# A change to a kernel

A Trainium2 kernel in Tile for eight cores. Each change is traced through the code before it is run; then its result is given, and at the end why.

## The inputs

From the reference program:

~~~python
kernel_name = 'mk_macaron_d1_jaxref_r4_709d52'
~~~

The reference program's inputs, by name, type and shape, before any split over the cores:

~~~text
L0_attn_hidden_states: bfloat16 [1, 2048, 512]
L0_attn_Wq: bfloat16 [512, 768]
L0_attn_Wk: bfloat16 [512, 768]
L0_attn_Wv: bfloat16 [512, 768]
L0_attn_Wa: bfloat16 [512, 6]
L0_attn_Wb: bfloat16 [512, 6]
L0_attn_Wg: bfloat16 [512, 768]
L0_attn_Wo: bfloat16 [768, 512]
L0_attn_conv_q: bfloat16 [768, 4]
L0_attn_conv_k: bfloat16 [768, 4]
L0_attn_conv_v: bfloat16 [768, 4]
L0_attn_rms_w: bfloat16 [128]
L0_ffn_gate_w: bfloat16 [8, 512]
L0_ffn_gate_b: bfloat16 [8]
L0_ffn_bias: bfloat16 [8]
L0_ffn_w1: bfloat16 [8, 352, 512]
L0_ffn_b1: bfloat16 [8, 352]
L0_ffn_w2: bfloat16 [8, 512, 352]
L0_ffn_b2: bfloat16 [8, 512]
~~~

## The kernel

This version passes the check below.

~~~python
import math
from contextlib import ExitStack
import ml_dtypes
import numpy as np
import concourse.bass as bass
from concourse import mybir
from concourse.libnrt import PhysicalAddress
from concourse.replica_groups import get_dma_mask_from_physical, logical_to_physical_core_id
FP32 = mybir.dt.float32
BF16 = mybir.dt.bfloat16
U32 = mybir.dt.uint32
ACT = mybir.ActivationFunctionType
ALU = mybir.AluOpType
ENG = mybir.EngineType
NC = 8
T = 256
D = 512
E = 8
H = 352
EH = E * H
NJ = EH // 128
NB = NJ // 2
W1P = ((0, 3), (3, 7), (7, 11))
W2P = ((0, 6), (6, 11))
MAGIC = 12582912.0
EPS = 1e-5
MESH = ("core_a", "core_b", "hbm")
def input_shard_spec():
    return {
        "L0_attn_hidden_states": (None, MESH, None),
        "L0_ffn_w1": ("hbm", None, ("core_a", "core_b")),
        "L0_ffn_w2": ("hbm", ("core_a", "core_b"), None),
    }
def _consts():
    bf = ml_dtypes.bfloat16
    sel = np.zeros((128, 3, 2, 128), np.float32)
    for i in range(3):
        for h in range(2):
            cols = slice(64 * h, 64 * h + 64)
            sel[2 * i + h, i, 0, cols] = 1.0
            sel[32 + 2 * i + h, i, 0, cols] = 1.0
            sel[64 + 2 * i + h, i, 1, cols] = 1.0
    selE = np.zeros((8, 2, 128), np.float32)
    for e in range(E):
        selE[e, e // 4, 32 * (e % 4) : 32 * (e % 4) + 32] = 1.0
    cf = np.zeros((128, 144), np.float32)
    cf[:, 0:128] = np.eye(128)
    pp = np.arange(128) % 64
    inv = (1.0 / 10000.0 ** ((2.0 * pp).astype(np.float32) / np.float32(128))).astype(np.float32)
    cf[:, 128] = (inv.astype(np.float64) / (2 * math.pi)).astype(np.float32)
    cf[:, 129] = math.pi / 2
    cf[:, 130] = EPS
    cf[:, 131] = -0.5
    cf[:, 136:144] = np.arange(8)
    carry = np.zeros((NC, 128, 16), np.float32)
    halo = np.zeros((NC, 24, 3), np.float32)
    for r in range(NC):
        carry[r, :, 0:r] = 1.0
        carry[r, :, 8 + r : 16] = 1.0
        if r > 0:
            for i in range(3):
                halo[r, (r - 1) * 3 + i, i] = 1.0
    idb = np.zeros((128, 258), np.float32)
    idb[:, 0:128] = np.eye(128)
    idb[:, 128:256] = -np.eye(128)
    idb[0:64, 256] = 1.0
    idb[64:128, 257] = 1.0
    return idb.astype(bf), sel.astype(bf), selE.astype(bf), cf, carry, halo.astype(bf)
def kernel(tc, ins, outs):
    nc = tc.nc
    g = lambda n: ins["L0_" + n]
    x_d = g("attn_hidden_states")
    out = outs[0]
    id_np, sel_np, selE_np, cf_np, carry_np, halo_np = _consts()
    id_d = nc.inline_tensor(id_np, name="id_tab")
    sel_d = nc.inline_tensor(sel_np, name="sel_tab")
    selE_d = nc.inline_tensor(selE_np, name="selE_tab")
    cf_d = nc.inline_tensor(cf_np, name="cf_tab")
    carry_d = nc.inline_tensor(carry_np, name="carry_tab")
    halo_d = nc.inline_tensor(halo_np, name="halo_tab")
    with ExitStack() as es:
        cst = es.enter_context(tc.tile_pool(name="cst", bufs=1))
        wp = es.enter_context(tc.tile_pool(name="wp", bufs=1))
        act = es.enter_context(tc.tile_pool(name="act", bufs=1))
        wk = es.enter_context(tc.tile_pool(name="wk", bufs=2))
        ps = es.enter_context(tc.tile_pool(name="ps", bufs=4, space=bass.MemoryType.PSUM))
        pst = es.enter_context(tc.tile_pool(name="pst", bufs=2, space=bass.MemoryType.PSUM))
        psy = es.enter_context(tc.tile_pool(name="psy", bufs=1, space=bass.MemoryType.PSUM))
        wes = ExitStack()
        raww = wes.enter_context(tc.tile_pool(name="raww", bufs=1))
        w1T = [wp.tile([128, 8, b - a, 128], BF16, name=f"w1T{a}") for a, b in W1P]
        w2T = [wp.tile([128, 8, b - a, 128], BF16, name=f"w2T{a}") for a, b in W2P]
        hbuf = cst.tile([24, D], BF16, name="hbuf")
        cbuf = cst.tile([128, 8, 9], FP32, name="cbuf")
        every = act.tile([128, 7, 2, D], BF16, name="every")
        cce = ExitStack()
        cc = cce.enter_context(
            tc.collective(replica_groups=[list(range(8))], shared_outs=[t[:] for t in w1T + w2T] + [hbuf[:], cbuf[:]], sems=7)
        )
        s_w1, s_w2, s_halo, s_carry = cc.sems[0:3], cc.sems[3:5], cc.sems[5], cc.sems[6]
        es.enter_context(tc.manual_schedule(engines={ENG.PE, ENG.Pool, ENG.DVE, ENG.Activation}))
        x0 = act.tile([128, 2, D], BF16, name="x0")
        xv = x_d[0].rearrange("(t p) d -> p t d", p=128)
        w1o = raww.tile([128, NB, 128], BF16, name="w1o")
        w1v = g("ffn_w1")[:, :, :].rearrange("e h d -> (e h) d").rearrange("(p j) d -> p j d", j=NB)
        idt = cst.tile([128, 258], BF16, name="idt")
        ident = idt[:, 0:128]
        nident = idt[:, 128:256]
        blk2 = idt[:, 256:258]
        w2o = raww.tile([128, 4, H], BF16, name="w2o")
        gw_n = cst.tile([8, D], BF16, name="gw_n")
        gb = cst.tile([128, 2, 8], BF16, name="gb")
        b1n = cst.tile([128, 2, NB], BF16, name="b1n")
        b2 = cst.tile([128, D], BF16, name="b2")
        cf = cst.tile([128, 144], FP32, name="cf")
        selE = cst.tile([128, 2, 128], BF16, name="selE")
        cmz = cst.tile([128, 2, 128], BF16, name="cmz")
        wz = cst.tile([128, 512], BF16, name="wz")
        nc.vector.memset(wz[:], 1.0)
        nc.vector.memset(cmz[:], 0.0)
        nc.vector.memset(selE[:], 0.0)
        nc.sync.dma_start(out=idt[:, 0:128], in_=id_d[:, 0:128])
        nc.scalar.dma_start(out=w1o[:, 0:3], in_=w1v[:, 0:3])
        nc.sync.dma_start(out=x0[:, 0], in_=xv[:, 0])
        nc.scalar.dma_start(out=x0[:, 1], in_=xv[:, 1])
        nc.sync.dma_start(out=w1o[:, 3:11], in_=w1v[:, 3:11])
        nc.scalar.dma_start(out=w2o[:], in_=g("ffn_w2")[:, :, :].rearrange("e p h -> p e h"))
        nhalf = cst.tile([128, 1], FP32, name="nhalf")
        nc.gpsimd.memset(nhalf[:], -0.5)
        nc.gpsimd.memset(b2[:], 0.0)
        nc.sync.dma_start(out=gw_n[:], in_=g("ffn_gate_w")[:, :])
        nc.sync.dma_start(out=gb[:, 0], in_=g("ffn_gate_b")[:].rearrange("(o e) -> o e", o=1).to_broadcast([128, 8]))
        nc.sync.dma_start(out=gb[:, 1], in_=g("ffn_bias")[:].rearrange("(o e) -> o e", o=1).to_broadcast([128, 8]))
        nc.sync.dma_start(out=cf[:], in_=cf_d[:, :])
        nc.sync.dma_start(out=b1n[:], in_=g("ffn_b1")[:, :].flatten().rearrange("(h p j) -> p h j", h=2, j=NB))
        nc.sync.dma_start(out=selE[0:8], in_=selE_d[:, :, :])
        nc.sync.dma_start(out=b2[0:8], in_=g("ffn_b2")[:, :])
        wab = cst.tile([128, 2, 4, 6], BF16, name="wab")
        cw = cst.tile([128, 3, 3, 2, 4], BF16, name="cw")
        rw = cst.tile([128, 2], BF16, name="rw")
        hsel = cst.tile([24, 3], BF16, name="hsel")
        cmask = cst.tile([128, 16], FP32, name="cmask")
        sel = cst.tile([128, 3, 2, 128], BF16, name="sel")
        for i, n in enumerate(("q", "k", "v")):
            nc.sync.dma_start(
                out=cw[:, i], in_=g("attn_conv_" + n)[:, :].rearrange("(i p e) k -> p i e k", i=3, p=128)
            )
        for i, n in enumerate(("Wa", "Wb")):
            nc.sync.dma_start(out=wab[:, i], in_=g("attn_" + n)[:, :].rearrange("(k p) c -> p k c", p=128))
        for b in range(2):
            nc.sync.dma_start(out=rw[64 * b : 64 * b + 64], in_=g("attn_rms_w")[:].rearrange("(p e) -> p e", e=2))
        nc.sync.dma_start(out=sel[:], in_=sel_d[:, :, :, :])
        nc.sync.dma_start(out=idt[:, 128:258], in_=id_d[:, 128:258])
        pid = nc.sync.partition_id()
        nc.sync.dma_start(out=hsel[:], in_=halo_d[bass.ds(pid, 1), :, :].rearrange("o p k -> p (o k)"))
        nc.sync.dma_start(out=cmask[:], in_=carry_d[bass.ds(pid, 1), :, :].rearrange("o p k -> p (o k)"))
        dum = cst.tile([8, 4], BF16, name="dum")
        nc.scalar.activation(dum[:, 0:1], wz[0:8, 0:1], ACT.Silu)
        class LN:
            def __init__(self, xin):
                self.xin = xin
            def stats(self):
                st = wk.tile([128, 6], FP32, tag="st", name="st")
                nc.vector.bn_stats(st[:], self.xin)
                self.mv = wk.tile([128, 2], FP32, tag="mv", name="mv")
                nc.vector.bn_aggr(self.mv[:], st[:])
                ve = wk.tile([128, 1], FP32, tag="ve", name="ve")
                nc.vector.tensor_scalar_add(ve[:], self.mv[:, 1:2], EPS)
                self.rs = wk.tile([128, 1], FP32, tag="rs", name="rs")
                nc.gpsimd.tensor_tensor(out=self.rs[:], in0=ve[:], in1=nhalf[:], op=ALU.pow)
            def apply_act(self, xn):
                nb = wk.tile([128, 1], FP32, tag="nb", name="nb")
                nm = wk.tile([128, 1], FP32, tag="nm", name="nm")
                nc.vector.tensor_scalar(out=nm[:], in0=self.mv[:, 0:1], scalar1=-1.0, scalar2=None, op0=ALU.mult)
                nc.gpsimd.tensor_mul(nb[:], nm[:], self.rs[:])
                nc.scalar.activation(xn, self.xin, ACT.Identity, scale=self.rs[:, 0:1], bias=nb[:, 0:1])
            def apply(self, xn):
                nc.vector.tensor_scalar(
                    out=xn, in0=self.xin, scalar1=self.mv[:, 0:1], scalar2=self.rs[:, 0:1], op0=ALU.subtract, op1=ALU.mult
                )
        def split_hl(y, hi, lo):
            nc.scalar.copy(hi, y)
            nc.vector.tensor_sub(lo, y, hi)
        def transpose_tile(xn, dst):
            p = pst.tile([128, 1024], BF16, tag="pt", name="pt")
            for k in range(4):
                nc.tensor.transpose(p[:, k * 128 : (k + 1) * 128], xn[:, k * 128 : (k + 1) * 128], ident)
            nc.vector.tensor_copy(out=dst, in_=p[:, 0:512].rearrange("p (k t) -> p k t", k=4))
        w1s = [raww.tile([128, b - a, 128], BF16, name=f"w1s{a}") for a, b in W1P]
        w2s = [raww.tile([128, b - a, 128], BF16, name=f"w2s{a}") for a, b in W2P]
        w2of = w2o[:].rearrange("p e h -> p (e h)")
        def share(src, own, pieces, n, eng, dst, sem):
            lo, hi = pieces[n]
            p = pst.tile([128, 1024], BF16, tag="pt", name="pt")
            for j in range(lo, hi):
                nc.tensor.transpose(p[:, (j - lo) * 128 : (j - lo + 1) * 128], src(j), ident)
            eng(own[n][:], p[:, 0 : 128 * (hi - lo)].rearrange("p (j d) -> p j d", d=128))
            inc = cc.remote_dma_broadcast_einops(dst[n][:], own[n][:], remote_sem=sem[n], repeat="R p j f -> S p R j f")
            cc.wait_inc(sem[n], inc, acquire=[dst[n][:]])
        def share_w1(n, eng):
            share(lambda j: w1o[:, j], w1s, W1P, n, eng, w1T, s_w1)
        def share_w2(n, eng):
            share(lambda j: w2of[:, j::NB], w2s, W2P, n, eng, w2T, s_w2)
        def w1block(n, k):
            j, half = n // 2, n % 2
            for t, (a, b) in zip(w1T, W1P):
                if a <= j < b:
                    return t[:, 2 * k + half, j - a]
        def w2block(n, q):
            j, half = n // 2, n % 2
            for t, (a, b) in zip(w2T, W2P):
                if a <= j < b:
                    return t[:].rearrange("p (q h) j d -> p q h j d", h=2)[:, q, half, j - a]
        gwT = cst.tile([128, 4, 8], BF16, name="gwT")
        b1T = cst.tile([128, 2, NB], FP32, name="b1T")
        def prep_small():
            p_ = pst.tile([128, 1024], BF16, tag="pt", name="pt")
            for k in range(4):
                nc.tensor.transpose(p_[:, k * 8 : k * 8 + 8], gw_n[:, k * 128 : (k + 1) * 128], ident[0:8, 0:8])
            nc.vector.tensor_copy(out=gwT[:].rearrange("p k e -> p (k e)"), in_=p_[:, 0:32])
        class Gate:
            def scores(self, xnT):
                sc = ps.tile([128, 2, 8], FP32, tag="ps", name="sc")
                for t in range(2):
                    for k in range(4):
                        nc.tensor.matmul(
                            sc[:, t], lhsT=xnT[:, k, t * 128 : (t + 1) * 128], rhs=gwT[:, k], start=(k == 0), stop=(k == 3)
                        )
                self.sc = sc
            def pick(self):
                s = wk.tile([128, 2, 8], FP32, tag="s", name="s")
                nc.vector.tensor_add(s[:], self.sc[:], gsum[:].unsqueeze(1).to_broadcast([128, 2, 8]))
                m8 = wk.tile([128, 2, 8], FP32, tag="m8", name="m8")
                i8 = wk.tile([128, 2, 8], U32, tag="i8", name="i8")
                for t in range(2):
                    nc.vector.max(m8[:, t], s[:, t])
                dd = wk.tile([128, 2, 1], FP32, tag="dd", name="dd")
                nc.vector.tensor_sub(dd[:], m8[:, :, 0:1], m8[:, :, 1:2])
                self.th = wk.tile([128, 2, 1], FP32, tag="th", name="th")
                nc.scalar.activation(self.th[:], dd[:], ACT.Tanh, scale=0.5)
                for t in range(2):
                    nc.vector.max_index(i8[:, t], m8[:, t], s[:, t])
                self.i8 = i8
            def onehot(self):
                idf = wk.tile([128, 2, 2], FP32, tag="idf", name="idf")
                nc.vector.tensor_copy(out=idf[:], in_=self.i8[:, :, 0:2])
                self.eq = wk.tile([128, 2, 2, 8], FP32, tag="eq", name="eq")
                nc.vector.tensor_tensor(
                    out=self.eq[:],
                    in0=cf[:, 136:144].unsqueeze(1).unsqueeze(1).to_broadcast([128, 2, 2, 8]),
                    in1=idf[:].unsqueeze(3).to_broadcast([128, 2, 2, 8]),
                    op=ALU.is_equal,
                )
                self.gg = wk.tile([128, 2, 2], FP32, tag="gg", name="gg")
                for u, v in ((0, 0.25), (1, -0.25)):
                    nc.vector.tensor_scalar(
                        out=self.gg[:, :, u : u + 1], in0=self.th[:], scalar1=v, scalar2=0.25, op0=ALU.mult, op1=ALU.add
                    )
            def weigh(self):
                em = wk.tile([128, 2, 2, 8], FP32, tag="em", name="em")
                nc.vector.tensor_mul(em[:], self.eq[:], self.gg[:].unsqueeze(3).to_broadcast([128, 2, 2, 8]))
                nc.vector.tensor_add(cmz[:, :, 0:8], em[:, :, 0], em[:, :, 1])
            def comb(self):
                self.combT = wk.tile([128, T], BF16, tag="combT", name="combT")
                p = ps.tile([128, 1024], BF16, tag="ps", name="pc")
                for t in range(2):
                    nc.tensor.transpose(p[:, t * 128 : (t + 1) * 128], cmz[:, t], ident)
                nc.vector.tensor_copy(out=self.combT[:], in_=p[:, 0:256])
                self.cbt = act.tile([128, 2, T], BF16, tag="cbt", name="cbt")
            def bcast(self):
                p = ps.tile([128, 2, T], FP32, tag="ps", name="pb")
                for u in range(2):
                    nc.tensor.matmul(p[:, u], lhsT=selE[:, u], rhs=self.combT[:], start=True, stop=True)
                nc.vector.tensor_copy(out=self.cbt[:], in_=p[:])
        def scale_h(h, cbt, j):
            nc.vector.tensor_mul(h[:, 2 * j : 2 * j + 2], h[:, 2 * j : 2 * j + 2], cbt[:])
        phs = {}
        def up_mm(j, xnT, s=slice(0, T)):
            if j not in phs:
                phs[j] = ps.tile([128, 2, T], FP32, tag="ps", name="ph")
            for u in range(2):
                for k in range(4):
                    nc.tensor.matmul(
                        phs[j][:, u, s], lhsT=w1block(2 * j + u, k), rhs=xnT[:, k, s], start=(k == 0), stop=(k == 3)
                    )
        def up_act(j, h):
            p = phs.pop(j)
            for u in range(2):
                nc.scalar.activation(h[:, 2 * j + u], p[:, u], ACT.Silu, bias=b1T[:, u, j : j + 1])
        def down(t, h, y, lo, hi):
            for n in range(lo, hi):
                nc.tensor.matmul(
                    y[:], lhsT=h[:, n, t * 128 : (t + 1) * 128], rhs=w2block(n, slice(0, 4)), start=False, stop=(n == NJ - 1)
                )
        def ytile(t, combT, res):
            y = psy.tile([128, D], FP32, tag=f"y{t}", name=f"y{t}")
            nc.tensor.matmul(y[:], lhsT=combT[:, t * 128 : (t + 1) * 128], rhs=b2[:], start=True, stop=False)
            for r in res:
                nc.tensor.matmul(y[:], lhsT=ident, rhs=r, start=False, stop=False)
            return y
        def warm(n):
            p = pst.tile([128, 512], FP32, tag="pt", name="pwarm")
            for _ in range(n):
                nc.tensor.matmul(p[:], lhsT=wz[:, 0:128], rhs=wz[:], start=True, stop=True)
        def send(oc, n, t, c):
            for arm in tc.SwitchCoreId([ENG.Pool], n=256):
                rank = arm.logical % 8
                peers = [logical_to_physical_core_id(arm.logical - rank + r, arm.node_id_4) for r in range(8)]
                masks = [get_dma_mask_from_physical(q, peers[0]) for q in peers]
                if rank == 0:
                    oc.wait_entry_barrier(synchronizes=[every[:, :, t, c]])
                    oc.wait_inc(oc.sems[n], sum(bin(m).count("1") for m in masks[1:]), acquire=[every[:, :, t, c]])
                    continue
                dst = PhysicalAddress.from_phys(peers[0], node_id=arm.node_id_4)
                oc.remote_dma(
                    every[:, rank - 1, t, c],
                    x3[:, t, c],
                    remote_sem=oc.sems[n],
                    pid=dst.pnc,
                    routing_id=dst.rid,
                    dma_engine_mask=masks[rank],
                )
        xnT = act.tile([128, 4, T], BF16, tag="xnT", name="xnT")
        xn = [wk.tile([128, D], BF16, tag="xn", name="xn") for t in range(2)]
        h = act.tile([128, NJ, T], BF16, tag="h", name="h")
        gt = Gate()
        done = 0
        ln = [LN(x0[:, t]) for t in range(2)]
        warm(4)
        share_w1(0, lambda o, i: nc.vector.tensor_copy(out=o, in_=i))
        ln[0].stats()
        share_w1(1, nc.scalar.copy)
        ln[1].stats()
        share_w1(2, nc.scalar.copy)
        ln[0].apply(xn[0][:])
        ln[1].apply(xn[1][:])
        warm(2)
        transpose_tile(xn[0], xnT[:, :, 0:128])
        transpose_tile(xn[1], xnT[:, :, 128:256])
        warm(1)
        up_mm(0, xnT)
        share_w2(0, nc.scalar.copy)
        prep_small()
        share_w2(1, nc.scalar.copy)
        nc.vector.tensor_copy(out=b1T[:], in_=b1n[:])
        up_act(0, h)
        gsum = cst.tile([128, 8], FP32, name="gsum")
        nc.vector.tensor_add(gsum[:], gb[:, 0], gb[:, 1])
        def ldw(nm):
            t = wp.tile([128, 4, 768], BF16, name=nm)
            nc.gpsimd.dma_start(out=t[:], in_=g("attn_" + nm)[:, :].rearrange("(k p) c -> p k c", p=128))
            return t
        wk_, wq, wv, wg = ldw("Wk"), ldw("Wq"), ldw("Wv"), ldw("Wg")
        wo = wp.tile([128, 3, 2, D], BF16, name="wo")
        nc.gpsimd.dma_start(out=wo[:], in_=g("attn_Wo")[:, :].rearrange("(i p e) n -> p i e n", i=3, p=128))
        nc.gpsimd.memset(every[:], 0.0)
        for j in range(1, NB):
            up_mm(j, xnT)
            up_act(j, h)
            if j == 1:
                gt.scores(xnT)
                gt.pick()
                gt.onehot()
                gt.weigh()
            if j == 4:
                gt.comb()
            if j == 5:
                gt.bcast()
            if j >= 6:
                for _ in range(2):
                    if done < j:
                        scale_h(h, gt.cbt, done)
                        done += 1
        while done < NB:
            scale_h(h, gt.cbt, done)
            done += 1
        cwf = cst.tile([128, 12, 4], FP32, name="cwf")
        cwv = cwf[:].rearrange("p (i c) k -> p i c k", c=4)
        nc.gpsimd.tensor_copy(out=cwv[:, :, 0], in_=cw[:, 1, :, 0])
        nc.gpsimd.tensor_scalar(out=cwv[:, :, 1], in0=cw[:, 0, :, 0], scalar1=-1.0, scalar2=None, op0=ALU.mult)
        nc.gpsimd.tensor_copy(out=cwv[:, :, 2:4], in_=cw[:, 2])
        diag = wp.tile([128, 12, 4, 128], BF16, name="diag")
        nc.gpsimd.affine_select(
            out=diag[:].rearrange("p c k m -> p (c k) m"),
            in_=cwf[:].rearrange("p c k -> p (c k)").unsqueeze(2).to_broadcast([128, 48, 128]),
            pattern=[[0, 48], [-1, 128]],
            compare_op=ALU.is_equal,
            fill=0.0,
            base=0,
            channel_multiplier=1,
        )
        wabx = cst.tile([128, 4, 128], BF16, name="wabx")
        nc.gpsimd.memset(wabx[:], 0.0)
        nc.gpsimd.tensor_copy(out=wabx[:, :, 0:6], in_=wab[:, 0])
        nc.gpsimd.tensor_copy(out=wabx[:, :, 32:38], in_=wab[:, 0])
        nc.gpsimd.tensor_copy(out=wabx[:, :, 64:70], in_=wab[:, 1])
        zer = cst.tile([64, T], BF16, name="zer")
        nc.gpsimd.memset(zer[:], 0.0)
        cmT = cst.tile([128, T], BF16, name="cmT")
        nc.gpsimd.memset(cmT[:], 0.0)
        ca = cst.tile([128, 6, 9], FP32, name="ca")
        cd = cst.tile([128, 6, 9], FP32, name="cd")
        nc.gpsimd.memset(ca[:], 0.0)
        nc.gpsimd.memset(cd[:], 0.0)
        rwf = cst.tile([128, 2], FP32, name="rwf")
        nc.gpsimd.tensor_copy(out=rwf[:], in_=rw[:])
        wes.close()
        att = es.enter_context(tc.tile_pool(name="att", bufs=1, reuse_waits="tile"))
        xT = att.tile([128, 4, T + 3], BF16, name="xT")
        xn2 = att.tile([128, 2, D], BF16, name="xn2")
        x1h = act.tile([128, 2, D], BF16, name="x1h")
        x1l = act.tile([128, 2, D], BF16, name="x1l")
        y1 = ytile(1, gt.combT, [x0[:, 1]])
        y0 = ytile(0, gt.combT, [x0[:, 0]])
        down(1, h, y1, 0, NJ)
        ln = LN(y1[:])
        ln.stats()
        ln.apply_act(xn2[:, 1])
        inc = cc.remote_dma_broadcast_einops(
            hbuf[:], xn2[125:128, 1], remote_sem=s_halo, repeat="R p f -> S (R p) f"
        )
        cc.wait_inc(s_halo, inc, acquire=[hbuf[:]])
        down(0, h, y0, 0, 16)
        transpose_tile(xn2[:, 1], xT[:, :, 3 + 128 : 3 + 256])
        split_hl(y1[:], x1h[:, 1], x1l[:, 1])
        down(0, h, y0, 16, NJ)
        ln = LN(y0[:])
        ln.stats()
        split_hl(y0[:], x1h[:, 0], x1l[:, 0])
        ln.apply_act(xn2[:, 0])
        raw = att.tile([128, 12, T + 3], BF16, name="raw")
        srcs = [c for i in range(3) for c in ((wk_, 256 * i), (wq, 256 * i), (wv, 256 * i), (wv, 256 * i + 1))]
        def proj(grp, lo, hi, eng):
            p = ps.tile([128, 512], FP32, tag="ps", name="pr")
            n = hi - lo
            pv = p[:, 0 : 3 * n].rearrange("p (c n) -> p c n", c=3)
            for u in range(3):
                w, off = srcs[3 * grp + u]
                end = 256 * (off // 256 + 1)
                for k in range(4):
                    nc.tensor.matmul(pv[:, u], lhsT=w[:, k, off:end:2], rhs=xT[:, k, lo:hi], start=(k == 0), stop=(k == 3))
            dst = raw[:, 3 * grp : 3 * grp + 3, lo:hi]
            if eng == "act":
                nc.scalar.copy(dst, pv)
            else:
                nc.vector.tensor_copy(out=dst, in_=pv)
        sg = att.tile([128, 3, 2, T], BF16, name="sg")
        def gate(i, t):
            s = slice(128 * t, 128 * t + 128)
            p = ps.tile([128, 2, 128], FP32, tag="ps", name="pg")
            for e in range(2):
                for k in range(4):
                    nc.tensor.matmul(
                        p[:, e],
                        lhsT=wg[:, k, 256 * i + e : 256 * (i + 1) : 2],
                        rhs=xT[:, k, 3 + 128 * t : 131 + 128 * t],
                        start=(k == 0),
                        stop=(k == 3),
                    )
            nc.scalar.activation(sg[:, i, :, s], p[:], ACT.Silu)
        for grp in range(4):
            proj(grp, 131, 259, "dve")
        p = ps.tile([128, 4, 4], FP32, tag="ps", name="phl")
        for k in range(4):
            nc.tensor.matmul(p[:, k, 0:3], lhsT=hbuf[:, k * 128 : (k + 1) * 128], rhs=hsel[:], start=True, stop=True)
        nc.vector.tensor_copy(out=xT[:, :, 0:3], in_=p[:, :, 0:3])
        transpose_tile(xn2[:, 0], xT[:, :, 3:131])
        gate(0, 1)
        csb = att.tile([128, 3, 2, T], BF16, name="csb")
        pk = att.tile([128, 9], FP32, name="pk")
        rs_ = {}
        hh = act.tile([128, NJ * T], BF16, tag="h", name="hh")
        mm = hh[:, 0 : 12 * T].rearrange("p (m i e t) -> p m i e t", m=2, i=3, e=2)
        loc = att.tile([128, 3, 2, T], FP32, name="loc")
        vv = att.tile([128, 3, 2, T], BF16, name="vv")
        def conv(c, p, start, stop):
            for k in range(4):
                nc.tensor.matmul(
                    p, lhsT=diag[:, c, k], rhs=raw[:, c, k : k + T], start=start and k == 0, stop=stop and k == 3
                )
        def angle(i):
            p = ps.tile([128, 512], FP32, tag="ps", name="pd")
            conv(4 * i, p[:, 0:T], True, False)
            conv(4 * i + 1, p[:, 0:T], False, True)
            u = wk.tile([128, T], FP32, tag="u", bufs=3, name="u")
            nc.scalar.activation(u[:], p[:, 0:T], ACT.Copy, scale=cf[:, 128:129])
            return u
        def reduce_angle(i, u):
            kk = wk.tile([128, T], FP32, tag="kk", name="kk")
            nc.vector.tensor_scalar_add(kk[:], u[:], MAGIC)
            r = wk.tile([128, T], FP32, tag="r", bufs=3, name="r")
            nc.vector.scalar_tensor_tensor(
                out=r[:], in0=kk[:], scalar=MAGIC, in1=u[:], op0=ALU.subtract, op1=ALU.subtract
            )
            rs_[i] = r
        def trig(i):
            r = rs_[i]
            ra = wk.tile([128, T], FP32, tag="ra", name="ra")
            nc.scalar.activation(ra[:], r[:], ACT.Abs)
            nc.scalar.activation(csb[:, i, 1], r[:], ACT.Sin, scale=-2 * math.pi)
            nc.scalar.activation(csb[:, i, 0], ra[:], ACT.Sin, scale=-2 * math.pi, bias=cf[:, 129:130])
        def vconv(i):
            p = ps.tile([128, 2, T], FP32, tag="ps", name="pv")
            for e in range(2):
                conv(4 * i + 2 + e, p[:, e], True, True)
            return p
        def mix(i):
            for m in range(2):
                nc.vector.tensor_mul(mm[:, m, i], vv[:, i], csb[:, i, m].unsqueeze(1).to_broadcast([128, 2, T]))
        def write(i):
            p = ps.tile([128, 2, T], FP32, tag="ps", name="pw")
            nc.tensor.matmul(p[:, 0], lhsT=ident, rhs=mm[:, 0, i, 0], start=True, stop=False)
            nc.tensor.matmul(p[:, 0], lhsT=nident, rhs=mm[:, 1, i, 1], start=False, stop=True)
            nc.tensor.matmul(p[:, 1], lhsT=ident, rhs=mm[:, 0, i, 1], start=True, stop=False)
            nc.tensor.matmul(p[:, 1], lhsT=ident, rhs=mm[:, 1, i, 0], start=False, stop=True)
            return p
        def scan(i, p, a):
            for e in range(2):
                nc.vector.tensor_tensor_scan(loc[:, i, e], a[:, 0], p[:, e], initial=0.0, op0=ALU.mult, op1=ALU.add)
        def decay(i, tag):
            p = psy.tile([128, 2, T], FP32, tag=tag, name="pdc")
            nc.tensor.matmul(p[:, 0], lhsT=sel[:, i, 0], rhs=abT[:], start=True, stop=True)
            nc.tensor.matmul(p[:, 1], lhsT=sel[:, i, 1], rhs=abT[:], start=True, stop=True)
            be = wk.tile([128, T], BF16, tag="be", bufs=3, name="be")
            nc.scalar.copy(be[:], p[:, 1])
            a = wk.tile([128, 1, T], FP32, tag="alS", bufs=3, name="alS")
            nc.scalar.copy(a[:, 0], p[:, 0])
            return a, be
        def strength(i, p, be):
            nc.vector.tensor_mul(vv[:, i], p[:], be[:].unsqueeze(1).to_broadcast([128, 2, T]))
        for e in range(2):
            nc.vector.tensor_scalar(out=wo[:, :, e], in0=wo[:, :, e], scalar1=rwf[:, e : e + 1], scalar2=None, op0=ALU.mult)
        proj(0, 0, 131, "act")
        pab = ps.tile([128, T], FP32, tag="ps", name="pab")
        for k in range(4):
            nc.tensor.matmul(pab[:], lhsT=wabx[:, k], rhs=xT[:, k, 3:], start=(k == 0), stop=(k == 3))
        th = att.tile([128, T], FP32, name="tha")
        nc.scalar.activation(th[:], pab[:], ACT.Tanh, scale=0.5)
        proj(1, 0, 131, "act")
        al32 = att.tile([128, T], FP32, name="al32")
        nc.vector.tensor_scalar(out=al32[:], in0=th[:], scalar1=0.5, scalar2=0.5, op0=ALU.mult, op1=ALU.add)
        abT = att.tile([128, T], BF16, name="abT")
        nc.vector.tensor_copy(out=abT[:], in_=al32[:])
        nc.vector.tensor_sub(abT[32:64], al32[32:64], abT[32:64])
        cum32 = att.tile([64, T], FP32, name="cum32")
        nc.vector.tensor_tensor_scan(cum32[:], al32[0:64], zer[:], initial=1.0, op0=ALU.mult, op1=ALU.add)
        u0 = angle(0)
        proj(2, 0, 131, "act")
        d0, be0 = decay(0, "y1")
        reduce_angle(0, u0)
        trig(0)
        nc.vector.tensor_copy(out=cmT[0:64], in_=cum32[:])
        nc.gpsimd.tensor_sub(cmT[32:64], cum32[32:64], cmT[32:64])
        v0 = vconv(0)
        u1 = angle(1)
        strength(0, v0, be0)
        mix(0)
        proj(3, 0, 131, "act")
        reduce_angle(1, u1)
        gate(1, 1)
        w0 = write(0)
        trig(1)
        d1, be1 = decay(1, "y0")
        scan(0, w0, d0)
        v1 = vconv(1)
        u2 = angle(2)
        strength(1, v1, be1)
        mix(1)
        d2, be2 = decay(2, "y1")
        v2 = vconv(2)
        reduce_angle(2, u2)
        w1_ = write(1)
        trig(2)
        scan(1, w1_, d1)
        strength(2, v2, be2)
        mix(2)
        gate(2, 1)
        gate(0, 0)
        w2_ = write(2)
        scan(2, w2_, d2)
        gate(1, 0)
        gate(2, 0)
        pc3 = pst.tile([128, 512], FP32, tag="pt", name="pc3")
        for i in range(3):
            nc.tensor.matmul(pc3[:, i : i + 1], lhsT=sel[:, i, 0], rhs=cmT[:, T - 1 : T], start=True, stop=True)
        nc.scalar.copy(pk[:, 6:9], pc3[:, 0:3])
        nc.scalar.activation(dum[:, 1:2], sg[0:8, 2, 1, 0:1], ACT.Sqrt, scale=0.0)
        nc.vector.tensor_copy(out=pk[:, 0:6], in_=loc[:].rearrange("p i e t -> p (i e) t")[:, :, T - 1])
        inc = cc.remote_dma_broadcast_einops(cbuf[:], pk[:], remote_sem=s_carry, repeat="R p f -> S p R f")
        cc.wait_inc(s_carry, inc, acquire=[cbuf[:]])
        pal = []
        for lo, hi in ((0, 2), (2, 3)):
            pa = ps.tile([128, 2, T], FP32, tag="ps", name="pcm")
            for i in range(lo, hi):
                nc.tensor.matmul(pa[:, i - lo], lhsT=sel[:, i, 0], rhs=cmT[:], start=True, stop=True)
                pal.append(pa[:, i - lo])
        yo = []
        for t in range(2):
            y = psy.tile([128, D], FP32, tag=f"y{t}", name=f"yo{t}")
            nc.tensor.matmul(y[:], lhsT=ident, rhs=x1h[:, t], start=True, stop=False)
            nc.tensor.matmul(y[:], lhsT=ident, rhs=x1l[:, t], start=False, stop=False)
            yo.append(y)
        warm(4)
        nc.vector.tensor_mul(
            cd[:, :, 1:9], cbuf[:, :, 0:6].rearrange("p r c -> p c r"), cmask[:, 0:8].unsqueeze(1).to_broadcast([128, 6, 8])
        )
        nc.vector.tensor_tensor(
            out=ca[:, :, 1:9].rearrange("p (i e) r -> p i e r", e=2),
            in0=cbuf[:, :, 6:9].rearrange("p r c -> p c r").unsqueeze(2).to_broadcast([128, 3, 2, 8]),
            in1=cmask[:, 8:16].unsqueeze(1).unsqueeze(1).to_broadcast([128, 3, 2, 8]),
            op=ALU.max,
        )
        cr = att.tile([128, 6, 9], FP32, name="cr")
        nc.vector.tensor_tensor_scan(
            cr[:].rearrange("p c r -> p (c r)"),
            ca[:].rearrange("p c r -> p (c r)"),
            cd[:].rearrange("p c r -> p (c r)"),
            initial=0.0,
            op0=ALU.mult,
            op1=ALU.add,
        )
        cce.close()
        ot = att.tile([128, 3, 2, T], BF16, name="ot")
        sq = hh[:, 12 * T : 18 * T].rearrange("p (i e t) -> p i e t", i=3, e=2)
        og = att.tile([128, 3, 2, T], BF16, name="og")
        rbS = att.tile([128, 3, T], BF16, name="rbS")
        r6 = att.tile([128, 3, 2, 2], BF16, name="r6")
        def fix(i):
            for e in range(2):
                c = 2 * i + e
                nc.vector.scalar_tensor_tensor(
                    out=ot[:, i, e], in0=pal[i], scalar=cr[:, c, 8:9], in1=loc[:, i, e], op0=ALU.mult, op1=ALU.add
                )
        def norm(i):
            nc.scalar.activation(sq[:, i], ot[:, i], ACT.Square)
            p = pst.tile([128, 2, 2], FP32, tag="pt", name="pss")
            for t in range(2):
                for e in range(2):
                    nc.tensor.matmul(
                        p[:, t], lhsT=sq[:, i, e, t * 128 : (t + 1) * 128], rhs=blk2, start=(e == 0), stop=(e == 1)
                    )
            ms = wk.tile([128, 2, 2], FP32, tag="ms", name="ms")
            nc.scalar.activation(ms[:], p[:], ACT.Sqrt, scale=1.0 / 128, bias=cf[:, 130:131])
            return ms
        def invert(i, ms):
            with nc.allow_low_precision(reason="bf16 operand of the output projection"):
                nc.vector.reciprocal(r6[:, i], ms[:])
            rx = wk.tile([128, 2, 2, 64], BF16, tag="rx", name="rx")
            nc.vector.tensor_copy(out=rx[:], in_=r6[:, i].unsqueeze(3).to_broadcast([128, 2, 2, 64]))
            p = ps.tile([128, 512], FP32, tag="ps", name="prb")
            for t in range(2):
                nc.tensor.matmul(
                    p[:, t * 128 : (t + 1) * 128],
                    lhsT=rx[:, t].rearrange("p h f -> p (h f)"),
                    rhs=ident,
                    start=True,
                    stop=True,
                )
            return p[:, 0:T]
        def norm_mul(i, b):
            nc.vector.tensor_mul(og[:, i], og[:, i], b.unsqueeze(1).to_broadcast([128, 2, T]))
        def oproj(i, t):
            for e in range(2):
                nc.tensor.matmul(
                    yo[t][:], lhsT=og[:, i, e, t * 128 : (t + 1) * 128], rhs=wo[:, i, e], start=False, stop=(i + e == 3)
                )
        x2h = act.tile([128, 2, D], BF16, name="x2h")
        x2l = act.tile([128, 2, D], BF16, name="x2l")
        xnT = act.tile([128, 4, T], BF16, tag="xnT", name="xnT2")
        xn = [wk.tile([128, D], BF16, tag="xn", name="xn") for t in range(2)]
        fix(0)
        nc.gpsimd.tensor_mul(og[:, 0], ot[:, 0], sg[:, 0])
        m0 = norm(0)
        warm(1)
        fix(1)
        nc.gpsimd.tensor_mul(og[:, 1], ot[:, 1], sg[:, 1])
        m1 = norm(1)
        rb0 = invert(0, m0)
        nc.scalar.copy(rbS[:, 0], rb0)
        warm(1)
        fix(2)
        rb1 = invert(1, m1)
        m2 = norm(2)
        nc.scalar.copy(rbS[:, 1], rb1)
        nc.scalar.activation(dum[:, 2:3], m2[0:8, 0, 0:1], ACT.Silu)
        nc.vector.tensor_mul(og[:, 2], ot[:, 2], sg[:, 2])
        norm_mul(0, rbS[:, 0])
        rb2 = invert(2, m2)
        norm_mul(1, rbS[:, 1])
        for t in range(2):
            oproj(0, t)
        norm_mul(2, rb2)
        for t in range(2):
            oproj(1, t)
        for t in range(2):
            oproj(2, t)
        lns = [LN(yo[t][:]) for t in range(2)]
        lns[0].stats()
        lns[0].apply_act(xn[0][:])
        lns[1].stats()
        warm(5)
        x3 = act.tile([128, 2, D], BF16, name="x3")
        h = act.tile([128, NJ, T], BF16, tag="h", name="h2")
        transpose_tile(xn[0], xnT[:, :, 0:128])
        lns[1].apply_act(xn[1][:])
        NF = 4
        for j in range(NF):
            if j == 2:
                transpose_tile(xn[1], xnT[:, :, 128:256])
            up_mm(j, xnT, slice(0, 128))
        for j in range(NF):
            up_mm(j, xnT, slice(128, 256))
            up_act(j, h)
        gt = Gate()
        done = 0
        for t in range(2):
            split_hl(yo[t][:], x2h[:, t], x2l[:, t])
        for j in range(NF, NB):
            up_mm(j, xnT)
            up_act(j, h)
            if j == NF:
                gt.scores(xnT)
                gt.pick()
                gt.onehot()
                gt.weigh()
            if j == 6:
                gt.comb()
            if j == 7:
                gt.bcast()
            if j >= 8:
                while done < j:
                    scale_h(h, gt.cbt, done)
                    done += 1
                    if j < NB - 1 and done % 3 == 0:
                        break
        while done < NB:
            scale_h(h, gt.cbt, done)
            done += 1
        oc = es.enter_context(tc.collective(replica_groups=[list(range(8))], shared_outs=[every[:]], sems=3))
        ov = out[0].rearrange("(r t p) d -> t p r d", t=2, p=128)
        def finish_part(n, t, c, y):
            nc.vector.tensor_copy(out=x3[:, t, c], in_=y[:, c])
            send(oc, n, t, c)
            nc.scalar.dma_start(out=ov[t][:, 0, c], in_=x3[:, t, c])
            nc.sync.dma_start(out=ov[t][:, 1:8, c], in_=every[:, :, t, c])
        y0 = ytile(0, gt.combT, [x2h[:, 0], x2l[:, 0]])
        down(0, h, y0, 0, NJ)
        finish_part(0, 0, slice(0, D), y0)
        y1 = psy.tile([128, D], FP32, tag="y1", name="y1")
        y1b = ps.tile([128, D], FP32, tag="ps", name="y1b")
        for y, c in ((y1, slice(0, 256)), (y1b, slice(256, 512))):
            nc.tensor.matmul(y[:, c], lhsT=gt.combT[:, 128:256], rhs=b2[:, c], start=True, stop=False)
            nc.tensor.matmul(y[:, c], lhsT=ident, rhs=x2h[:, 1, c], start=False, stop=False)
            nc.tensor.matmul(y[:, c], lhsT=ident, rhs=x2l[:, 1, c], start=False, stop=False)
        for n, y in ((0, y1), (1, y1b)):
            c = slice(256 * n, 256 * n + 256)
            for j in range(NJ):
                nc.tensor.matmul(
                    y[:, c],
                    lhsT=h[:, j, 128:256],
                    rhs=w2block(j, slice(2 * n, 2 * n + 2)),
                    start=False,
                    stop=(j == NJ - 1),
                )
            finish_part(1 + n, 1, c, y)
~~~

## The check

Each version is built for the chip and then run in the instruction-level simulator with its race detector on. The run must end, and the outputs must be finite and agree with the reference within bounds. A version can fail by a data race, a semaphore race, a deadlock, NaN or inf, wrong values, a read of memory that it has not written, or a refusal by the build. The simulator fills memory that was never written with NaN and refuses most reads of bytes that still belong to an earlier tile. Tile gives a tile its slot at its first write; tiles of one tag take their slots in the order in which the code first writes them, while other ready work may be reordered; a deadlock over slots is found when the kernel is built.

## Change 1, to the kernel above

~~~diff
--- before.py
+++ after.py
@@ -20,7 +20,7 @@
 EH = E * H
 NJ = EH // 128
 NB = NJ // 2
-W1P = ((0, 3), (3, 7), (7, 11))
+W1P = ((0, 2), (2, 6), (6, 11))
 W2P = ((0, 6), (6, 11))
 MAGIC = 12582912.0
 EPS = 1e-5
@@ -120,10 +120,10 @@
         nc.vector.memset(cmz[:], 0.0)
         nc.vector.memset(selE[:], 0.0)
         nc.sync.dma_start(out=idt[:, 0:128], in_=id_d[:, 0:128])
-        nc.scalar.dma_start(out=w1o[:, 0:3], in_=w1v[:, 0:3])
+        nc.scalar.dma_start(out=w1o[:, 0:2], in_=w1v[:, 0:2])
         nc.sync.dma_start(out=x0[:, 0], in_=xv[:, 0])
         nc.scalar.dma_start(out=x0[:, 1], in_=xv[:, 1])
-        nc.sync.dma_start(out=w1o[:, 3:11], in_=w1v[:, 3:11])
+        nc.sync.dma_start(out=w1o[:, 2:11], in_=w1v[:, 2:11])
         nc.scalar.dma_start(out=w2o[:], in_=g("ffn_w2")[:, :, :].rearrange("e p h -> p e h"))
         nhalf = cst.tile([128, 1], FP32, name="nhalf")
         nc.gpsimd.memset(nhalf[:], -0.5)
@@ -168,12 +168,20 @@
                 nc.vector.tensor_scalar_add(ve[:], self.mv[:, 1:2], EPS)
                 self.rs = wk.tile([128, 1], FP32, tag="rs", name="rs")
                 nc.gpsimd.tensor_tensor(out=self.rs[:], in0=ve[:], in1=nhalf[:], op=ALU.pow)
-            def apply_act(self, xn):
+                self.nm = wk.tile([128, 1], FP32, tag="nm", name="nm")
+                nc.vector.tensor_scalar(out=self.nm[:], in0=self.mv[:, 0:1], scalar1=-1.0, scalar2=None, op0=ALU.mult)
+            def apply_both(self, xn):
                 nb = wk.tile([128, 1], FP32, tag="nb", name="nb")
-                nm = wk.tile([128, 1], FP32, tag="nm", name="nm")
-                nc.vector.tensor_scalar(out=nm[:], in0=self.mv[:, 0:1], scalar1=-1.0, scalar2=None, op0=ALU.mult)
-                nc.gpsimd.tensor_mul(nb[:], nm[:], self.rs[:])
-                nc.scalar.activation(xn, self.xin, ACT.Identity, scale=self.rs[:, 0:1], bias=nb[:, 0:1])
+                nc.gpsimd.tensor_mul(nb[:], self.nm[:], self.rs[:])
+                nc.scalar.activation(xn[:, 256:512], self.xin[:, 256:512], ACT.Identity, scale=self.rs[:, 0:1], bias=nb[:, 0:1])
+                nc.vector.tensor_scalar(
+                    out=xn[:, 0:256],
+                    in0=self.xin[:, 0:256],
+                    scalar1=self.mv[:, 0:1],
+                    scalar2=self.rs[:, 0:1],
+                    op0=ALU.subtract,
+                    op1=ALU.mult,
+                )
             def apply(self, xn):
                 nc.vector.tensor_scalar(
                     out=xn, in0=self.xin, scalar1=self.mv[:, 0:1], scalar2=self.rs[:, 0:1], op0=ALU.subtract, op1=ALU.mult
@@ -337,8 +345,8 @@
         warm(2)
         transpose_tile(xn[0], xnT[:, :, 0:128])
         transpose_tile(xn[1], xnT[:, :, 128:256])
-        warm(1)
-        up_mm(0, xnT)
+        up_mm(0, xnT, slice(0, 128))
+        up_mm(0, xnT, slice(128, 256))
         share_w2(0, nc.scalar.copy)
         prep_small()
         share_w2(1, nc.scalar.copy)
@@ -415,7 +423,7 @@
         down(1, h, y1, 0, NJ)
         ln = LN(y1[:])
         ln.stats()
-        ln.apply_act(xn2[:, 1])
+        ln.apply_both(xn2[:, 1])
         inc = cc.remote_dma_broadcast_einops(
             hbuf[:], xn2[125:128, 1], remote_sem=s_halo, repeat="R p f -> S (R p) f"
         )
@@ -426,8 +434,8 @@
         down(0, h, y0, 16, NJ)
         ln = LN(y0[:])
         ln.stats()
+        ln.apply_both(xn2[:, 0])
         split_hl(y0[:], x1h[:, 0], x1l[:, 0])
-        ln.apply_act(xn2[:, 0])
         raw = att.tile([128, 12, T + 3], BF16, name="raw")
         srcs = [c for i in range(3) for c in ((wk_, 256 * i), (wq, 256 * i), (wv, 256 * i), (wv, 256 * i + 1))]
         def proj(grp, lo, hi, eng):
@@ -459,12 +467,12 @@
                     )
             nc.scalar.activation(sg[:, i, :, s], p[:], ACT.Silu)
         for grp in range(4):
-            proj(grp, 131, 259, "dve")
+            proj(grp, 131, 259, "dve" if grp < 2 else "act")
         p = ps.tile([128, 4, 4], FP32, tag="ps", name="phl")
         for k in range(4):
             nc.tensor.matmul(p[:, k, 0:3], lhsT=hbuf[:, k * 128 : (k + 1) * 128], rhs=hsel[:], start=True, stop=True)
+        transpose_tile(xn2[:, 0], xT[:, :, 3:131])
         nc.vector.tensor_copy(out=xT[:, :, 0:3], in_=p[:, :, 0:3])
-        transpose_tile(xn2[:, 0], xT[:, :, 3:131])
         gate(0, 1)
         csb = att.tile([128, 3, 2, T], BF16, name="csb")
         pk = att.tile([128, 9], FP32, name="pk")
@@ -514,8 +522,8 @@
             nc.tensor.matmul(p[:, 1], lhsT=ident, rhs=mm[:, 0, i, 1], start=True, stop=False)
             nc.tensor.matmul(p[:, 1], lhsT=ident, rhs=mm[:, 1, i, 0], start=False, stop=True)
             return p
-        def scan(i, p, a):
-            for e in range(2):
+        def scan(i, p, a, es_=(0, 1)):
+            for e in es_:
                 nc.vector.tensor_tensor_scan(loc[:, i, e], a[:, 0], p[:, e], initial=0.0, op0=ALU.mult, op1=ALU.add)
         def decay(i, tag):
             p = psy.tile([128, 2, T], FP32, tag=tag, name="pdc")
@@ -557,7 +565,6 @@
         mix(0)
         proj(3, 0, 131, "act")
         reduce_angle(1, u1)
-        gate(1, 1)
         w0 = write(0)
         trig(1)
         d1, be1 = decay(1, "y0")
@@ -571,15 +578,16 @@
         reduce_angle(2, u2)
         w1_ = write(1)
         trig(2)
-        scan(1, w1_, d1)
         strength(2, v2, be2)
+        scan(1, w1_, d1, (0,))
         mix(2)
+        scan(1, w1_, d1, (1,))
+        gate(1, 1)
         gate(2, 1)
-        gate(0, 0)
         w2_ = write(2)
         scan(2, w2_, d2)
-        gate(1, 0)
-        gate(2, 0)
+        for i in range(3):
+            gate(i, 0)
         pc3 = pst.tile([128, 512], FP32, tag="pt", name="pc3")
         for i in range(3):
             nc.tensor.matmul(pc3[:, i : i + 1], lhsT=sel[:, i, 0], rhs=cmT[:, T - 1 : T], start=True, stop=True)
@@ -664,27 +672,27 @@
                 nc.tensor.matmul(
                     yo[t][:], lhsT=og[:, i, e, t * 128 : (t + 1) * 128], rhs=wo[:, i, e], start=False, stop=(i + e == 3)
                 )
-        x2h = act.tile([128, 2, D], BF16, name="x2h")
-        x2l = act.tile([128, 2, D], BF16, name="x2l")
+        x2 = act.tile([128, 2, D], FP32, name="x2")
         xnT = act.tile([128, 4, T], BF16, tag="xnT", name="xnT2")
         xn = [wk.tile([128, D], BF16, tag="xn", name="xn") for t in range(2)]
         fix(0)
         nc.gpsimd.tensor_mul(og[:, 0], ot[:, 0], sg[:, 0])
         m0 = norm(0)
-        warm(1)
+        warm(2)
         fix(1)
         nc.gpsimd.tensor_mul(og[:, 1], ot[:, 1], sg[:, 1])
         m1 = norm(1)
+        warm(2)
+        fix(2)
         rb0 = invert(0, m0)
+        m2 = norm(2)
         nc.scalar.copy(rbS[:, 0], rb0)
-        warm(1)
-        fix(2)
         rb1 = invert(1, m1)
-        m2 = norm(2)
         nc.scalar.copy(rbS[:, 1], rb1)
         nc.scalar.activation(dum[:, 2:3], m2[0:8, 0, 0:1], ACT.Silu)
+        warm(1)
+        norm_mul(0, rbS[:, 0])
         nc.vector.tensor_mul(og[:, 2], ot[:, 2], sg[:, 2])
-        norm_mul(0, rbS[:, 0])
         rb2 = invert(2, m2)
         norm_mul(1, rbS[:, 1])
         for t in range(2):
@@ -696,38 +704,38 @@
             oproj(2, t)
         lns = [LN(yo[t][:]) for t in range(2)]
         lns[0].stats()
-        lns[0].apply_act(xn[0][:])
+        lns[0].apply_both(xn[0][:])
         lns[1].stats()
         warm(5)
         x3 = act.tile([128, 2, D], BF16, name="x3")
         h = act.tile([128, NJ, T], BF16, tag="h", name="h2")
         transpose_tile(xn[0], xnT[:, :, 0:128])
-        lns[1].apply_act(xn[1][:])
+        lns[1].apply_both(xn[1][:])
         NF = 4
         for j in range(NF):
             if j == 2:
                 transpose_tile(xn[1], xnT[:, :, 128:256])
             up_mm(j, xnT, slice(0, 128))
+        gt = Gate()
         for j in range(NF):
             up_mm(j, xnT, slice(128, 256))
             up_act(j, h)
-        gt = Gate()
-        done = 0
-        for t in range(2):
-            split_hl(yo[t][:], x2h[:, t], x2l[:, t])
-        for j in range(NF, NB):
-            up_mm(j, xnT)
-            up_act(j, h)
-            if j == NF:
+            if j == 0:
                 gt.scores(xnT)
                 gt.pick()
                 gt.onehot()
                 gt.weigh()
+        done = 0
+        for j in range(NF, NB):
+            up_mm(j, xnT)
+            up_act(j, h)
+            if j < NF + 2:
+                nc.scalar.copy(x2[:, j - NF], yo[j - NF][:])
+            if j == 5:
+                gt.comb()
             if j == 6:
-                gt.comb()
-            if j == 7:
                 gt.bcast()
-            if j >= 8:
+            if j >= 7:
                 while done < j:
                     scale_h(h, gt.cbt, done)
                     done += 1
@@ -739,19 +747,17 @@
         oc = es.enter_context(tc.collective(replica_groups=[list(range(8))], shared_outs=[every[:]], sems=3))
         ov = out[0].rearrange("(r t p) d -> t p r d", t=2, p=128)
         def finish_part(n, t, c, y):
-            nc.vector.tensor_copy(out=x3[:, t, c], in_=y[:, c])
+            nc.vector.tensor_add(x3[:, t, c], y[:, c], x2[:, t, c])
             send(oc, n, t, c)
             nc.scalar.dma_start(out=ov[t][:, 0, c], in_=x3[:, t, c])
             nc.sync.dma_start(out=ov[t][:, 1:8, c], in_=every[:, :, t, c])
-        y0 = ytile(0, gt.combT, [x2h[:, 0], x2l[:, 0]])
+        y0 = ytile(0, gt.combT, [])
         down(0, h, y0, 0, NJ)
         finish_part(0, 0, slice(0, D), y0)
         y1 = psy.tile([128, D], FP32, tag="y1", name="y1")
         y1b = ps.tile([128, D], FP32, tag="ps", name="y1b")
         for y, c in ((y1, slice(0, 256)), (y1b, slice(256, 512))):
             nc.tensor.matmul(y[:, c], lhsT=gt.combT[:, 128:256], rhs=b2[:, c], start=True, stop=False)
-            nc.tensor.matmul(y[:, c], lhsT=ident, rhs=x2h[:, 1, c], start=False, stop=False)
-            nc.tensor.matmul(y[:, c], lhsT=ident, rhs=x2l[:, 1, c], start=False, stop=False)
         for n, y in ((0, y1), (1, y1b)):
             c = slice(256 * n, 256 * n + 256)
             for j in range(NJ):
~~~

### Trace

1. The diff, in order.
- `W1P` becomes `((0,2),(2,6),(6,11))`. It sizes `w1T*`, `w1s*`, the transposes in tag `pt`, and the broadcasts on `s_w1`.
- The `w1o` loads are cut at 2 rather than 3.
- `LN.stats` now makes `self.nm` (tag `nm`). `apply_both` writes columns 256:512 on ScalarE and 0:256 on VectorE.
- `up_mm(0)` becomes two halves, and a `warm(1)` goes.
- `apply_both` replaces `apply_act` for `xn2` and `xn`; for `y0` it moves before `split_hl`.
- `proj` groups 2 and 3 evacuate on ScalarE. The `xT[:, :, 0:3]` copy follows `transpose_tile`.
- `scan` can do one `e`; `gate(1,1)`, `gate(0,0)` and the scan(1) halves move.
- `x2` FP32 replaces `x2h`/`x2l`.
- The norm/invert section is reordered, with other warm counts.
- The second gate moves to j=0, `comb` to 5, `bcast` to 6, scaling to j>=7.
- `finish_part` adds `x2`; the identity residual matmuls go.

2. W1 pieces. Lengths 2+4+5 = 11 = NB. The largest `pt` use is 5·128 = 640 bf16 of 1024, or 1280 bytes of a 2 KiB bank. Names `w1T0, w1T2, w1T6` differ from `w2T0, w2T6`. `w1block` trips: n=0 gives j=0, piece 0; n=11 gives j=5, piece (2,6), index 3; n=21 gives j=10, piece (6,11), index 4. Loads 0:2 and 2:11 cover all eleven blocks. The wait count is the `inc` returned by the call, so no constant goes stale. Closed.

3. `up_mm(0)` halves. Does a start in the second half damage the first? The groups run one after another: u=0 k=0..3 over columns 0:128, then u=1, then the second half. The Trainium skill's PSUM page says `first_mm` clears bits over the bank, not data. No finished group is added to again, so its sums stand. All 256 columns of both u are written before `up_act(0, h)`.

4. `nm`. `stats` writes it on VectorE after `bn_aggr` wrote `mv`, and `apply_both` reads `self.nm` on Pool, from SBUF. The first two LN objects write `nm` and never read it; the two slots then go free for later writers. For `lns`, object 0 holds slot 0 and object 1 slot 1, each read by its own `apply_both`. At most two are live. Closed.

5. `apply_both` on PSUM. ScalarE reads `self.xin[:, 256:512]` and VectorE reads `self.xin[:, 0:256]` of the same `y` tile. Can they collide? [128,512] FP32 is one bank, and the Trainium skill's PSUM page counts read against read by two engines in one bank and quadrant as a collision, disjoint columns included. The semaphores here are not hand-written, however: both accesses go through one tile, and Tile serializes any same-bank pair of two engines within a tensor. `manual_schedule` fixes order on the queues; nothing printed takes the accesses out of the tracking (no `tile_critical`). The VectorE half therefore follows the ScalarE half, costing time only. Both orders in the queues agree with program order, so no cycle arises.

6. Readers of the halves. The halo broadcast reads `xn2[125:128, 1]`, all 512 columns; the two writes cover 0:256 and 256:512, and the read is of the same tile, so it depends on both. `transpose_tile` likewise. Arithmetic: (x−mean)·rs on one half and rs·x + (−mean·rs) on the other, the same value up to rounding.

7. Halo hunk. `phl` is written on PE and held in one `ps` slot; then four transposes into `pt`, VectorE copies `pt` out, then copies `p[:, :, 0:3]`. `p` is still the `phl` tile, since `transpose_tile` has its own local `p`. Columns 0:3 and 3:131 are both written before `proj(0, 0, 131)`.

8. Scan section slots, `ps` with 4. At `w1_` the live tiles are `v2` and `w1_`; `v1` went at `strength(1)`, `u2` at its activation, `w0` at `scan(0)`. `strength(2)` and the two scans free them before `gate(1,1)` and `gate(2,1)`. `w2_` is read by `scan(2)`, then three gates each freed by their Silu. The `alS` tag has 3 slots for d0, d1, d2. `loc[:, 1, 0]` and `loc[:, 1, 1]` are both written before `pk`. `dum` reads `sg[0:8,2,1,0:1]`, written by `gate(2,0)` above it. No stall on a later release.

9. Norm section. `ms` has 2 slots: m0, m1, then m2. The write of m2 needs m0's reader, the reciprocal in `invert(0, m0)`, which now stands before `norm(2)`. `fix(2)` still precedes both `norm(2)` and `og[:, 2]`. `ps` holds two `pcm` tiles plus rb0 and rb1; `pcm` frees at fix(1) and fix(2), before rb0, so rb2 finds room. `pt` tiles are each read by the Sqrt or never read. `norm_mul(0)` follows Pool's write of `og[:, 0]` by a tracked dependency.

10. Second FFN slots. ph0..ph3 fill the four `ps` slots. At j=0 the second half of ph0 is written, `up_act(0)` reads it, then `sc` takes the slot. Does `sc` wait on anything later? Its only release is `up_act(0)`, earlier in ScalarE order. `scores` reads all of `xnT`; both transposes were emitted before, the second at j==2 of the prior loop. Tanh on ScalarE waits for VectorE, which waits for `sc`; `up_mm(1)` comes after on PE. No cycle. ph4 and ph5 take freed slots; `pc` at j=5 and `pb` at j=6 follow.

11. Scaling. j=7: indices 0,1,2, break at 3; j=8: 3,4,5; j=9: 6,7,8; j=10: 9; the tail does 10. Every index has been activated, and `cbt` was written at j=6, so each block is scaled once.

12. `x2`. Size 2·512·4 = 4096 bytes per partition, equal to the two bf16 tiles removed. It is written at j=4 from `yo[0]` and j=5 from `yo[1]`, ahead of `ytile(0)` retaking `y0` and of `y1`. `tensor_add` has one PSUM input and one SBUF input, legal for VectorE. `ytile(0, gt.combT, [])` still begins with start=True, and `down` ends with stop. Residual counted once for t=0, and for both halves of t=1.

13. Weighing. Nothing met a fault. The riskiest new access is the two-engine read of one PSUM bank in `apply_both`; the shared tile `self.xin`, whose same-bank accesses are ordered by Tile, closes it. Next is `gt.scores` among four full slots, closed by `up_act(j, h)` just above it. The forecast is a pass.

Verdict before the run: it passes the check (chance of passing: 86 in 100).

### Result

The version passed the check.

## Why change 1 passed

A near version deadlocked:

~~~text
concourse.bass_interp.DeadlockException: Deadlock detected!
Tile sc_1140 (needed by I-1141, InstMatmult from kernel.py::234) is waiting for a slot of tag 'ps' of pool 'ps' (bufs=4); all of that tag's slots are held by ph_1098, ph_1107, ph_1122, ph_1131.
If the tiles on a line above must be live at the same time, raise bufs= for their tag or give some of them another tag.
Core 0, ins I-1142, InstMatmult from kernel.py::234 deadlocked waiting for instruction I-1141, InstMatmult from kernel.py::234 to start in instruction I-1142
Core 0, ins I-1143, InstMatmult from kernel.py::234 deadlocked waiting for instruction I-1142, InstMatmult from kernel.py::234 to start in instruction I-1143
[cut]
~~~

From that version to this one:

~~~diff
--- before.py
+++ after.py
@@ -718,11 +718,12 @@
             up_mm(j, xnT, slice(0, 128))
         gt = Gate()
-        gt.scores(xnT)
-        gt.pick()
-        gt.onehot()
-        gt.weigh()
         for j in range(NF):
             up_mm(j, xnT, slice(128, 256))
             up_act(j, h)
+            if j == 0:
+                gt.scores(xnT)
+                gt.pick()
+                gt.onehot()
+                gt.weigh()
         done = 0
         for j in range(NF, NB):
~~~

The tightest place is the second gate. `up_mm(j, xnT, slice(0, 128))` for j = 0 to 3 first-writes four `ph` tiles, filling all four slots of tag `ps`. `gt.scores` needs a fifth.

The only release of ph0 is `up_act(0, h)`. It reads all 256 columns, so it needs `up_mm(0, xnT, slice(128, 256))` first.

Here `if j == 0:` stands directly after those two calls. PE finishes ph0, ScalarE reads it, and its slot goes to `sc` while ph1 to ph3 stay held. Nothing in that path waits on `sc`.

The near version called `gt.scores(xnT)` before the loop. Its message says `sc_1140` waits for a slot of `ps` while `ph_1098`, `ph_1107`, `ph_1122` and `ph_1131` hold all four. PE is under `manual_schedule`, so the second-half matmuls queue behind the scores matmuls. No `up_act` could then become ready, and no slot could ever free. The message's next lines show the following matmuls queued behind I-1141.

The deciding rule is that a slot frees only after its tile's last access. It comes from the message and from the code's order.

The other delicate access, `apply_both` reading one PSUM bank from ScalarE and VectorE, is through a single tile. Tile serializes such a pair.

The trace in hindsight. The forecast was right. Step 10 decided it: it named ph0 to ph3 as filling the four slots, `up_act(0)` as the only release, and its place above the scores call. The near version's message confirms that slot count and those holders. Step 2 has one false figure, which does not change the forecast: 1280 bytes is the largest W1 piece, not the largest `pt` use. `share_w2(0)` puts 6·128 = 768 bf16, or 1536 bytes, into a `pt` tile, and the `pwarm` and `pc3` tiles are a full 2 KiB each, so every use still fits one bank. The other recounts agree: 4096 bytes for `x2` against the two tiles removed, and scaled blocks 0 to 10 once each. The pass settles, for the simulator, the `ms` reuse of step 9. The bank sharing of step 5 rests on Tile's ordering of the shared tile. Neither was run on a chip.

To carry over. When a matmul group that needs its own PSUM slot is moved among tiles that already fill the tag, check that the call releasing one of them, and every matmul that call needs, comes earlier in the fixed engine order.
